# A change to a kernel

A Trainium2 kernel in raw Bass. Each change is traced through the code before it is run; then its result is given, and at the end why.

## The inputs

From the reference program:

~~~python
kernel_name = 'mk_dlrm_tower_d1_rec_r8_851d7a'
~~~

The reference program's inputs, by name, type and shape:

~~~text
dense_ctx: float32 [2048, 16]
ids: int32 [2048, 40]
tbl_0: float32 [1000, 64]
tbl_1: float32 [12500, 64]
tbl_2: float32 [1250, 64]
tbl_3: float32 [1250, 64]
tbl_4: float32 [125000, 64]
tbl_5: float32 [12500, 64]
tbl_6: float32 [12500, 64]
tbl_7: float32 [1000, 64]
tbl_8: float32 [125000, 64]
tbl_9: float32 [12500, 64]
tbl_10: float32 [1000, 64]
tbl_11: float32 [1000, 64]
tbl_12: float32 [1000, 64]
tbl_13: float32 [125000, 64]
tbl_14: float32 [1000, 64]
tbl_15: float32 [1250, 64]
tbl_16: float32 [1250, 64]
tbl_17: float32 [12500, 64]
tbl_18: float32 [1000, 64]
tbl_19: float32 [1250, 64]
tbl_20: float32 [1000, 64]
tbl_21: float32 [1000, 64]
tbl_22: float32 [1250, 64]
tbl_23: float32 [12500, 64]
tbl_24: float32 [1250, 64]
tbl_25: float32 [12500, 64]
tbl_26: float32 [12500, 64]
tbl_27: float32 [1000, 64]
tbl_28: float32 [1250, 64]
tbl_29: float32 [1000, 64]
tbl_30: float32 [1000, 64]
tbl_31: float32 [1000, 64]
tbl_32: float32 [1000, 64]
tbl_33: float32 [1000, 64]
tbl_34: float32 [1000, 64]
tbl_35: float32 [1000, 64]
tbl_36: float32 [1000, 64]
tbl_37: float32 [1000, 64]
tbl_38: float32 [1000, 64]
tbl_39: float32 [1000, 64]
W_top1: float32 [796, 512]
b_top1: float32 [512]
W_top2: float32 [512, 256]
b_top2: float32 [256]
W_top3: float32 [256, 1]
L0_rec_param: float32 [64, 780, 64]
~~~

## The kernel

This version passes the check below.

~~~python
from contextlib import ExitStack
from itertools import product
import concourse.bass as bass
import numpy as np
from concourse import mybir
F32 = mybir.dt.float32
I32 = mybir.dt.int32
ALU = mybir.AluOpType
ACT = mybir.ActivationFunctionType
AX = mybir.AxisListType
P = 128
FIELDS = 40
E = 64
B = 2048
CH = 512
NCH = B // CH
BT = CH // P
DENSE = 16
H1, H2 = 512, 256
DUOS = FIELDS // 2
KEPT = 4
ROWS = 2 * KEPT
BATCH = 4
FIELD_UNITS = []
for _m in range(1, DUOS):
    FIELD_UNITS += [("full", _m, _k) for _k in range(KEPT if _m >= KEPT else 0, _m)]
    if _m % 2:
        FIELD_UNITS.append(("diag", _m - 1, _m))
NF = len(FIELD_UNITS) // BATCH
NS = DUOS - KEPT
DVE_SUMS = [KEPT + i for i in (1, 4, 7, 10, 13, 15)]
ACT_SUMS = [m for m in range(KEPT, DUOS) if m not in DVE_SUMS]
BATCHES = []
for _j in range(NF):
    BATCHES.append(("fields", _j))
    if _j % 2 and _j // 2 < NS:
        BATCHES.append(("samples", KEPT + _j // 2))
NB = len(BATCHES)
NU = BATCH * NB
AT = {x: n for n, x in enumerate(BATCHES)}
assert NU == 200 and NF * BATCH == len(FIELD_UNITS)
QUADS = BATCH // 2
SLOTS = 16
GROUP_BATCHES = SLOTS // QUADS
FGROUPS = -(-NF // GROUP_BATCHES)
SGROUPS = NS * 2 * ROWS // P
PER_GROUP = NS // SGROUPS
GROUPS = [("fields", 0), ("fields", 1), ("samples", 0), ("fields", 2), ("fields", 3), ("samples", 1), ("fields", 4)]
NG = len(GROUPS)
GROUP_NO = {x: n for n, x in enumerate(GROUPS)}
assert NG == FGROUPS + SGROUPS and SGROUPS * PER_GROUP == NS
DENSE_ROW = 2 * (NF * QUADS - (FGROUPS - 1) * SLOTS)
assert DENSE_ROW + DENSE <= 32
RING = 3
PROD = 2 * BATCH
DPROD = 3
APROD = 6
RAW = 4
STAGE = 4
ZS = 11
TURN = 10
LEAD = 12
FLIGHT = 4
FIRST = {0: 0}
LAST = {}
for _b, (_kind, _x) in enumerate(BATCHES):
    for _i in range(BATCH):
        _u = BATCH * _b + _i
        _used = FIELD_UNITS[BATCH * _x + _i][1:] if _kind == "fields" else (_x,)
        for _d in _used:
            LAST[_d] = _u
        for _d in range(max(_used) + 1):
            FIRST.setdefault(_d, _u)
AUX_AT = {}
DUO_AT = {}
_at = -TURN
_early = min(FIRST[_d] - TURN * _d for _d in range(DUOS)) - LEAD
for _c in range(NCH):
    for _d in range(DUOS):
        _at = max(0, min(max(_at + TURN - 1, NU * _c + TURN * _d + _early), NU * _c + FIRST[_d]))
        DUO_AT[_c, _d] = _at
        AUX_AT.setdefault(_at, []).append(("duo", _c, _d))
for _c in range(NCH):
    AUX_AT.setdefault(NU * _c + BATCH * (AT["samples", 11] + 3), []).append(("turn", _c, 0))
for _c in range(NCH - 1):
    AUX_AT.setdefault(NU * (_c + 1) + BATCH, []).append(("turn", _c, 1))
    for _m, _x in zip(DVE_SUMS, [("h1", _c, 0), ("h1", _c, 1), ("h1", _c, 2), ("h1", _c, 3), ("h2", _c, 0), ("h2", _c, 1)]):
        AUX_AT.setdefault(NU * (_c + 1) + BATCH * (AT["samples", _m] + 1), []).append(_x)
    AUX_AT.setdefault(NU * (_c + 2) - 1, []).append(("y", _c, 0))
AUX = [x for at in sorted(AUX_AT) for x in AUX_AT[at]]
AUX_NO = {x: n for n, x in enumerate(AUX)}
SUM_AT = {}
for _c in range(NCH):
    for _b, (_kind, _x) in enumerate(BATCHES):
        if _kind == "fields":
            SUM_AT[NU * _c + BATCH * _b + (8 if _b + 1 < NB and BATCHES[_b + 1][0] == "samples" else 6)] = (_c, _x)
PLACE = {}
FREED = {}
_until = []
for _c in range(NCH):
    for _d in range(0, DUOS, 2):
        _free = [n for n, last in enumerate(_until) if last + RING + 1 < DUO_AT[_c, _d]]
        _n = _free[0] if _free else len(_until)
        FREED[_c, _d] = _until[_n] if _free else None
        _until[_n : _n + 1] = [NU * _c + max(LAST[_d], LAST[_d + 1])]
        PLACE[_c, _d], PLACE[_c, _d + 1] = 2 * _n, 2 * _n + 1
PLACES = 2 * len(_until)
def pair_index(r, c):
    return r * (2 * FIELDS - 1 - r) // 2 + c - r - 1
def fm_mlp_kernel(nc, dense_t, ids_t, tables, param_b, W1g, b1t, W2t, b2t, W3t, out):
    out_v = out.rearrange("(a n) o -> a (n o)", n=CH)
    with ExitStack() as ctx:
        def sb(name, shape, dt=F32):
            return ctx.enter_context(nc.sbuf_tensor(name, shape, dt))
        def sem(name):
            return ctx.enter_context(nc.semaphore(name))
        ident = sb("ident", [P, P])
        sel = sb("sel", [P, 62])
        idx = sb("idx", [P, NCH, FIELDS, BT], I32)
        kept = sb("kept", [P, 2, BT, KEPT * P])
        stage = sb("stage", [P, STAGE, BT, P])
        emb = sb("emb", [P, PLACES, CH])
        raw = sb("raw", [P, RAW, BATCH * P])
        prod = sb("prod", [P, PROD, 2, CH])
        act_prod = sb("act_prod", [P, APROD, 2, CH])
        dve_prod = sb("dve_prod", [P, DPROD, 2, CH])
        sums = sb("sums", [P, BT, NS * 2 * ROWS])
        z = sb("z", [P, ZS, CH])
        W1 = sb("W1", [P, NG, H1])
        W2 = sb("W2", [P, H1 // P, H2])
        W3 = sb("W3", [P, H2 // P])
        b1 = sb("b1", [P, H1 // P])
        b2 = sb("b2", [P, H2 // P])
        h1 = sb("h1", [P, H1 // P, CH])
        h2 = sb("h2", [P, H2 // P, CH])
        y_out = sb("y_out", [1, CH])
        ring = ctx.enter_context(nc.psum_tensor("ring", [P, RING, 2, CH], F32))
        z_ps = ctx.enter_context(nc.psum_tensor("z_ps", [P, CH], F32))
        aux = ctx.enter_context(nc.psum_tensor("aux", [P, CH], F32))
        first_idx_loaded = sem("first_idx_loaded")
        idx_loaded = sem("idx_loaded")
        consts_loaded = sem("consts_loaded")
        consts_made = sem("consts_made")
        ident_zero = sem("ident_zero")
        sel_zero = sem("sel_zero")
        pool_waited = sem("pool_waited")
        kept_gathered = [[sem(f"kept_gathered{i}_{j}") for j in range(KEPT)] for i in range(2)]
        stage_gathered = [sem(f"stage_gathered{i}") for i in range(STAGE)]
        raw_loaded = [sem(f"raw_loaded{i}") for i in range(RAW)]
        unit_ready = sem("unit_ready")
        prod_done = sem("prod_done")
        act_reduced = sem("act_reduced")
        dve_reduced = sem("dve_reduced")
        group_summed = sem("group_summed")
        z_saved = sem("z_saved")
        dense_loaded = sem("dense_loaded")
        aux_ready = sem("aux_ready")
        aux_saved = sem("aux_saved")
        tail_ready = sem("tail_ready")
        tail_saved = sem("tail_saved")
        stored = sem("stored")
        def staged(c, d):
            if d < KEPT:
                return kept[:, c % 2, :, P * d : P * d + P], kept_gathered[c % 2][d], c // 2
            n = NS * c + d - KEPT
            return stage[:, n % STAGE, :, :], stage_gathered[n % STAGE], n // STAGE
        def z_place(c, kind, g):
            return (NG * c + GROUP_NO[kind, g]) % ZS
        def z_tenant(c, kind, g):
            return (NG * c + GROUP_NO[kind, g] - ZS) // NG
        def sampled(c, m, t):
            by = DVE_SUMS if m in DVE_SUMS else ACT_SUMS
            return BT * (len(by) * c + by.index(m)) + t
        def group_end(c, by, g):
            return BT * (len(by) * c + sum(1 for m in by if m < KEPT + PER_GROUP * (g + 1)))
        def sums_of(m):
            return slice(2 * ROWS * (m - KEPT), 2 * ROWS * (m - KEPT + 1))
        block = ctx.enter_context(nc.Block())
        @block.sync
        def _(sp):
            def load_weights(n):
                if n >= RAW:
                    sp.wait_ge(unit_ready, BATCH * (n - RAW + 1))
                sp.dma_start(raw[:, n % RAW, :], param_b[n % NB]).then_inc(raw_loaded[n % RAW], 16)
            def load_dense(c):
                sp.wait_ge(z_saved, FGROUPS * (c + 1))
                sp.dma_start(
                    z[DENSE_ROW : DENSE_ROW + DENSE, z_place(c, "fields", FGROUPS - 1), :],
                    dense_t[:, CH * c : CH * c + CH],
                ).then_inc(dense_loaded, 16)
            sp.dma_start(idx[:, 0, :, :], ids_t[:, 0, :, :]).then_inc(first_idx_loaded, 16)
            for n in range(2):
                load_weights(n)
            sp.dma_start(idx[:, 1:, :, :], ids_t[:, 1:, :, :]).then_inc(idx_loaded, 16)
            for n in range(2, RAW):
                load_weights(n)
            sp.dma_start(b1[:], b1t).then_inc(consts_loaded, 16)
            sp.dma_start(b2[:], b2t).then_inc(consts_loaded, 16)
            sp.dma_start(W3[:], W3t).then_inc(consts_loaded, 16)
            sp.dma_start(W1[:], W1g).then_inc(consts_loaded, 16)
            sp.dma_start(W2[:], W2t).then_inc(consts_loaded, 16)
            for n in range(RAW, NCH * NB):
                load_weights(n)
                if n >= NB and n % NB == RAW + 1:
                    load_dense(n // NB - 1)
            load_dense(NCH - 1)
        @block.gpsimd
        def _(pool):
            pool.memset(ident[:], 0.0).then_inc(ident_zero, 1)
            pool.wait_ge(ident_zero, 1)
            pool.affine_select(
                out=ident[:], in_=ident[:], compare_op=ALU.not_equal, fill=1.0, base=0, pattern=[[-1, P]],
                channel_multiplier=1,
            ).then_inc(consts_made, 1)
            pool.wait_ge(first_idx_loaded, 16)
            pool.sem_inc(pool_waited, 1)
            for n in range(NCH * DUOS):
                c, d = divmod(n, DUOS)
                to, landed, times = staged(c, d)
                if n == DUOS:
                    pool.wait_ge(idx_loaded, 16)
                if d < KEPT:
                    if c >= 2:
                        pool.wait_ge(prod_done, NU * (c - 2) + BATCH * (AT["samples", DUOS - 1] + 1))
                else:
                    at = NS * c + d - KEPT - STAGE
                    if at >= 0:
                        pool.wait_ge(aux_ready, AUX_NO["duo", at // NS, at % NS + KEPT] + 1)
                if n:
                    _, landed_last, times_last = staged((n - 1) // DUOS, (n - 1) % DUOS)
                    pool.wait_ge(landed_last, 16 * 2 * BT * (times_last + 1))
                    pool.sem_inc(pool_waited, 1)
                for i, (f, t) in enumerate(product((2 * d, 2 * d + 1), range(BT))):
                    if i == FLIGHT:
                        pool.wait_ge(landed, 16 * (2 * BT * times + FLIGHT))
                        pool.sem_inc(pool_waited, 1)
                    pool.indirect_dma_start(
                        to[:, t, E * (f % 2) : E * (f % 2) + E], None, tables[f],
                        bass.IndirectOffsetOnAxis(ap=idx[:, c, f, t : t + 1], axis=0),
                    ).then_inc(landed, 16)
        @block.scalar
        def _(act):
            def save_aux(kind, c, n):
                act.wait_ge(aux_ready, AUX_NO[kind, c, n] + 1)
                if kind == "duo":
                    if n % 2 == 0 and FREED[c, n] is not None:
                        act.wait_ge(prod_done, FREED[c, n] + 1)
                    act.activation(emb[:, PLACE[c, n], :], aux[:], ACT.Copy).then_inc(aux_saved, 1)
                elif kind == "turn":
                    if z_tenant(c, "samples", n) >= 0:
                        act.wait_ge(aux_ready, AUX_NO["h1", z_tenant(c, "samples", n), H1 // P - 1] + 1)
                    act.activation(z[:, z_place(c, "samples", n), :], aux[:], ACT.Copy).then_inc(aux_saved, 1)
                elif kind == "h1":
                    if (c, n) == (0, 0):
                        act.wait_ge(consts_loaded, 16 * 5)
                    act.activation(h1[:, n, :], aux[:], ACT.Relu, bias=b1[:, n : n + 1]).then_inc(aux_saved, 1)
                elif kind == "h2":
                    act.activation(h2[:, n, :], aux[:], ACT.Relu, bias=b2[:, n : n + 1]).then_inc(aux_saved, 1)
                else:
                    if c:
                        act.wait_ge(stored, 16 * c)
                    act.activation(y_out[:], aux[0:1, :], ACT.Copy).then_inc(aux_saved, 1)
                    act.wait_ge(aux_saved, AUX_NO[kind, c, n] + 1)
                    act.dma_start(out_v[c : c + 1, :], y_out[:]).then_inc(stored, 16)
            def save_z(c, g):
                act.wait_ge(group_summed, FGROUPS * c + g + 1)
                if z_tenant(c, "fields", g) >= 0:
                    act.wait_ge(aux_ready, AUX_NO["h1", z_tenant(c, "fields", g), H1 // P - 1] + 1)
                act.activation(z[:, z_place(c, "fields", g), :], z_ps[:], ACT.Copy).then_inc(z_saved, 1)
            def reduce(c, m, t):
                g = (m - KEPT) // PER_GROUP
                if c:
                    act.wait_ge(aux_ready, AUX_NO["turn", c - 1, g] + 1)
                act.wait_ge(prod_done, NU * c + BATCH * AT["samples", m] + t + 1)
                for j in range(2 * ROWS):
                    at = E * (j % ROWS)
                    part = act_prod[:, sampled(c, m, t) % APROD, j // ROWS, at : at + E]
                    at = sums_of(m).start + j
                    op = act.activation(part, part, ACT.Copy, accum_out=sums[:, t, at : at + 1])
                op.then_inc(act_reduced, 1)
            for n in range(NCH * NB):
                for t in reversed(range(BT)):
                    c, b = divmod(n - 1 - t, NB)
                    if c >= 0 and BATCHES[b][0] == "samples" and BATCHES[b][1] in ACT_SUMS:
                        reduce(c, BATCHES[b][1], t)
                for u in range(BATCH * n, BATCH * n + BATCH):
                    for kind, c, i in AUX_AT.get(u, ()):
                        save_aux(kind, c, i)
                    if u in SUM_AT:
                        c, j = SUM_AT[u]
                        if j % GROUP_BATCHES == GROUP_BATCHES - 1 or j == NF - 1:
                            save_z(c, j // GROUP_BATCHES)
            last = NCH - 1
            save_z(last, FGROUPS - 1)
            act.wait_ge(tail_ready, 1)
            act.activation(z[:, z_place(last, "samples", 1), :], aux[:], ACT.Copy).then_inc(tail_saved, 1)
            for m in range(H1 // P):
                act.wait_ge(tail_ready, 1 + m + 1)
                act.activation(h1[:, m, :], ring[:, m // 2, m % 2, :], ACT.Relu, bias=b1[:, m : m + 1]).then_inc(
                    tail_saved, 1
                )
            for m in range(H2 // P):
                act.wait_ge(tail_ready, 1 + H1 // P + m + 1)
                act.activation(h2[:, m, :], ring[:, 2, m, :], ACT.Relu, bias=b2[:, m : m + 1]).then_inc(tail_saved, 1)
            act.wait_ge(tail_ready, 1 + H1 // P + H2 // P + 1)
            act.wait_ge(stored, 16 * last)
            act.activation(y_out[:], aux[0:1, :], ACT.Copy).then_inc(tail_saved, 1)
            act.wait_ge(tail_saved, 1 + H1 // P + H2 // P + 1)
            act.dma_start(out_v[last : last + 1, :], y_out[:]).then_inc(stored, 16)
            act.wait_ge(stored, 16 * NCH)
        @block.vector
        def _(dve):
            def reduce(c, m, t):
                if c and t == 0:
                    dve.wait_ge(aux_ready, AUX_NO["turn", c - 1, (m - KEPT) // PER_GROUP] + 1)
                dve.wait_ge(prod_done, NU * c + BATCH * AT["samples", m] + t + 1)
                dve.tensor_reduce(
                    sums[:, t, sums_of(m)], dve_prod[:, sampled(c, m, t) % DPROD, :, :].rearrange("p a (j e) -> p (a j) e", e=E), AX.X,
                    ALU.add,
                ).then_inc(dve_reduced, 1)
            dve.memset(sel[:], 0.0).then_inc(sel_zero, 1)
            dve.wait_ge(sel_zero, 1)
            dve.memset(sel[0:E, 30:31], 1.0).then_inc(consts_made, 1)
            dve.memset(sel[E:P, 31:32], 1.0).then_inc(consts_made, 1)
            unreduced = None
            for n in range(NCH * NU):
                c, u = divmod(n, NU)
                kind, x = BATCHES[u // BATCH]
                t = u % BATCH
                dve.wait_ge(unit_ready, n + 1)
                if kind == "fields":
                    shape, m, k = FIELD_UNITS[BATCH * x + t]
                    if shape == "full":
                        by = emb[:, PLACE[c, k] : PLACE[c, k] + 1, :].to_broadcast([P, 2, CH])
                    else:
                        by = emb[:, PLACE[c, m] : PLACE[c, m] + 2, :]
                    to = prod[:, (BATCH * (NF * c + x) + t) % PROD, :, :]
                else:
                    by = kept[:, c % 2, t : t + 1, :].to_broadcast([P, 2, CH])
                    made = sampled(c, x, t)
                    if x in ACT_SUMS:
                        if made >= APROD:
                            dve.wait_ge(act_reduced, made - APROD + 1)
                        to = act_prod[:, made % APROD, :, :]
                    else:
                        if made >= DPROD:
                            dve.wait_ge(dve_reduced, made - DPROD + 1)
                        to = dve_prod[:, made % DPROD, :, :]
                dve.tensor_tensor(to, ring[:, n % RING, :, :], by, ALU.mult).then_inc(prod_done, 1)
                if unreduced:
                    reduce(*unreduced)
                unreduced = (c, x, t) if kind == "samples" and x in DVE_SUMS else None
                if unreduced and t == BT - 1:
                    reduce(*unreduced)
                    unreduced = None
        @block.tensor
        def _(pe):
            pe.wait_ge(consts_made, 3)
            def layer1(to, c, m, groups):
                for g in groups:
                    mm = pe.matmul(
                        to, W1[:, g, P * m : P * m + P], z[:, (NG * c + g) % ZS, :], start=(g == 0), stop=(g == NG - 1)
                    )
                return mm
            def layer2(to, m, groups):
                for g in groups:
                    mm = pe.matmul(
                        to, W2[:, g, P * m : P * m + P], h1[:, g, :], start=(g == 0), stop=(g == H1 // P - 1)
                    )
                return mm
            def layer3(to):
                for g in range(H2 // P):
                    mm = pe.matmul(to, W3[:, g : g + 1], h2[:, g, :], start=(g == 0), stop=(g == H2 // P - 1))
                return mm
            def turn_sums(c, g):
                pe.wait_ge(act_reduced, group_end(c, ACT_SUMS, g))
                pe.wait_ge(dve_reduced, group_end(c, DVE_SUMS, g))
                for t in range(BT):
                    mm = pe.transpose(aux[:, P * t : P * t + P], sums[:, t, P * g : P * g + P], ident[:])
                return mm
            def spare_bank(kind, c, n):
                no = AUX_NO[kind, c, n]
                if no:
                    pe.wait_ge(aux_saved, no)
                if kind == "duo":
                    source, landed, times = staged(c, n)
                    pe.wait_ge(landed, 16 * 2 * BT * (times + 1))
                    for t in range(BT):
                        mm = pe.transpose(aux[:, P * t : P * t + P], source[:, t, :], ident[:])
                elif kind == "turn":
                    mm = turn_sums(c, n)
                elif kind == "h1":
                    if n == 0:
                        pe.wait_ge(consts_loaded, 16 * 5)
                        pe.wait_ge(dense_loaded, 16 * (c + 1))
                    mm = layer1(aux[:], c, n, range(NG))
                elif kind == "h2":
                    mm = layer2(aux[:], n, range(H1 // P))
                else:
                    mm = layer3(aux[0:1, :])
                mm.then_inc(aux_ready, 1)
            def make_unit(n):
                c, u = divmod(n, NU)
                kind, x = BATCHES[u // BATCH]
                t = u % BATCH
                at = n // BATCH
                if t == 0:
                    pe.wait_ge(raw_loaded[at % RAW], 16 * (at // RAW + 1))
                newest = max([d for d in range(DUOS) if FIRST[d] == u], default=0)
                if newest:
                    pe.wait_ge(aux_saved, AUX_NO["duo", c, newest] + 1)
                if n >= RING:
                    pe.wait_ge(prod_done, n - RING + 1)
                if kind == "fields":
                    shape, m, k = FIELD_UNITS[BATCH * x + t]
                    odd = m if shape == "full" else k
                    w = raw[:, at % RAW, P * t : P * t + P]
                    pe.matmul(ring[:, n % RING, 0, :], w[0:E], emb[0:E, PLACE[c, m], :], start=True, stop=True)
                    pe.matmul(
                        ring[:, n % RING, 1, :], w[E:P], emb[E:P, PLACE[c, odd], :], start=True, stop=True
                    ).then_inc(unit_ready, 1)
                else:
                    columns = emb[:, PLACE[c, x], P * t : P * t + P]
                    pe.matmul(ring[:, n % RING, 0, :], columns[0:E], raw[0:E, at % RAW, :], start=True, stop=True)
                    pe.matmul(
                        ring[:, n % RING, 1, :], columns[E:P], raw[E:P, at % RAW, :], start=True, stop=True
                    ).then_inc(unit_ready, 1)
            def sum_batch(c, j):
                pe.wait_ge(prod_done, NU * c + BATCH * (AT["fields", j] + 1))
                g = j // GROUP_BATCHES
                if j % GROUP_BATCHES == 0 and c + g:
                    pe.wait_ge(z_saved, FGROUPS * c + g)
                for i in range(QUADS):
                    slot = (QUADS * j + i) % SLOTS
                    for q in range(4):
                        mm = pe.matmul(
                            z_ps[32 * q : 32 * q + 32, :], sel[:, 30 - 2 * slot : 62 - 2 * slot],
                            prod[:, (BATCH * (NF * c + j) + 2 * i + q // 2) % PROD, q % 2, :],
                            start=(slot == 0), stop=(slot == SLOTS - 1 or (j == NF - 1 and i == QUADS - 1)),
                        )
                if j % GROUP_BATCHES == GROUP_BATCHES - 1 or j == NF - 1:
                    mm.then_inc(group_summed, 1)
            for n in range(NCH * NU):
                for kind, c, i in AUX_AT.get(n, ()):
                    spare_bank(kind, c, i)
                make_unit(n)
                if n in SUM_AT:
                    sum_batch(*SUM_AT[n])
            last = NCH - 1
            sum_batch(last, NF - 1)
            pe.wait_ge(aux_saved, len(AUX))
            turn_sums(last, SGROUPS - 1).then_inc(tail_ready, 1)
            pe.wait_ge(z_saved, FGROUPS * NCH - 1)
            for m in range(H1 // P):
                layer1(ring[:, m // 2, m % 2, :], last, m, range(NG - 2))
            pe.wait_ge(tail_saved, 1)
            pe.wait_ge(dense_loaded, 16 * NCH)
            for m in range(H1 // P):
                layer1(ring[:, m // 2, m % 2, :], last, m, range(NG - 2, NG)).then_inc(tail_ready, 1)
            for m in range(H2 // P):
                if m == 0:
                    for g in range(H1 // P):
                        pe.wait_ge(tail_saved, 1 + g + 1)
                        mm = layer2(ring[:, 2, m, :], m, [g])
                else:
                    mm = layer2(ring[:, 2, m, :], m, range(H1 // P))
                mm.then_inc(tail_ready, 1)
            pe.wait_ge(tail_saved, 1 + H1 // P + H2 // P)
            layer3(aux[0:1, :]).then_inc(tail_ready, 1)
def kernel(**inputs):
    import concourse.bacc as bacc
    from concourse.bass_utils import run_bass_kernel_spmd
    nc = bacc.Bacc("TRN2", target_bir_lowering=False, num_devices=1)
    W = {k: np.asarray(v) for k, v in inputs.items()}
    param = W["L0_rec_param"]
    param_b = np.zeros((NB, 2, E, BATCH, 2, E), param.dtype)
    W1g = np.zeros((P, NG, H1), W["W_top1"].dtype)
    for b, (kind, x) in enumerate(BATCHES):
        for i, side in product(range(BATCH), range(2)):
            if kind == "samples":
                for h in range(2):
                    r, c = 2 * i + h, 2 * x + side
                    param_b[b, side, :, i, h] = param[:, pair_index(r, c)]
                    g, row = divmod(2 * ROWS * (x - KEPT) + ROWS * side + r, P)
                    W1g[row, GROUP_NO["samples", g]] = W["W_top1"][pair_index(r, c)]
                continue
            shape, m, k = FIELD_UNITS[BATCH * x + i]
            q, j = divmod(2 * (BATCH * x + i) + side, 4)
            g, slot = divmod(q, SLOTS)
            for h in range(2):
                row = 32 * j + 2 * slot + h
                if shape == "full":
                    r, c = 2 * k + h, 2 * m + side
                    param_b[b, side, :, i, h] = param[:, pair_index(r, c)]
                elif side == 0 and h == 1:
                    r, c = 2 * m, 2 * m + 1
                    param_b[b, side, :, i, h] = param[:, pair_index(r, c)].T
                elif side == 1 and h == 0:
                    r, c = 2 * k, 2 * k + 1
                    param_b[b, side, :, i, h] = param[:, pair_index(r, c)]
                else:
                    continue
                W1g[row, GROUP_NO["fields", g]] = W["W_top1"][pair_index(r, c)]
    W1g[DENSE_ROW : DENSE_ROW + DENSE, NG - 1] = W["W_top1"][-DENSE:]
    arrays = {
        "dense_t": np.ascontiguousarray(W["dense_ctx"].T),
        "ids_t": np.ascontiguousarray(W["ids"].reshape(NCH, BT, P, FIELDS).transpose(2, 0, 3, 1)),
        "param_b": param_b.reshape(NB, P, BATCH * P),
        "W1g": W1g,
        "b1t": np.ascontiguousarray(W["b_top1"].reshape(H1 // P, P).T),
        "W2t": np.ascontiguousarray(W["W_top2"].reshape(H1 // P, P, H2).transpose(1, 0, 2)),
        "b2t": np.ascontiguousarray(W["b_top2"].reshape(H2 // P, P).T),
        "W3t": np.ascontiguousarray(W["W_top3"].reshape(H2 // P, P).T),
    }
    for f in range(FIELDS):
        arrays[f"tbl_{f}"] = np.ascontiguousarray(W[f"tbl_{f}"])
    ap = {
        name: nc.dram_tensor(name, a.shape, mybir.dt.from_np(a.dtype), kind="ExternalInput").ap()
        for name, a in arrays.items()
    }
    out = nc.dram_tensor("out", (B, 1), F32, kind="ExternalOutput").ap()
    tables = [ap[f"tbl_{f}"] for f in range(FIELDS)]
    fm_mlp_kernel(
        nc, ap["dense_t"], ap["ids_t"], tables, ap["param_b"], ap["W1g"], ap["b1t"], ap["W2t"], ap["b2t"], ap["W3t"],
        out,
    )
    r = run_bass_kernel_spmd(nc, [arrays], core_ids=[0])
    return r.results[0]["out"]
~~~

## The check

Each version is built for the chip and then run in the instruction-level simulator with its race detector on. The run must end, and the outputs must be finite and agree with the reference within bounds. A version can fail by a data race, a semaphore race, a deadlock, NaN or inf, wrong values, a read of memory that it has not written, or a refusal by the build. The simulator fills memory that was never written with NaN and refuses most reads of bytes that still belong to an earlier tile.

## Change 1, to the kernel above

~~~diff
--- before.py
+++ after.py
@@ -18,23 +18,31 @@
 DENSE = 16
 H1, H2 = 512, 256
 DUOS = FIELDS // 2
-KEPT = 4
-ROWS = 2 * KEPT
+ROWS = 8
+ROW_DUOS = ROWS // 2
+HALVES = 2
+KEPT = HALVES * ROW_DUOS
 BATCH = 4
+SAMPLES = []
+for _m in range(ROW_DUOS, DUOS):
+    SAMPLES.append((_m, 0))
+    if _m >= 12:
+        SAMPLES.append((_m, 1))
 FIELD_UNITS = []
 for _m in range(1, DUOS):
-    FIELD_UNITS += [("full", _m, _k) for _k in range(KEPT if _m >= KEPT else 0, _m)]
+    _from = ROW_DUOS * sum(1 for _x, _h in SAMPLES if _x == _m)
+    FIELD_UNITS += [("full", _m, _k) for _k in range(_from, _m)]
     if _m % 2:
         FIELD_UNITS.append(("diag", _m - 1, _m))
 NF = len(FIELD_UNITS) // BATCH
-NS = DUOS - KEPT
-DVE_SUMS = [KEPT + i for i in (1, 4, 7, 10, 13, 15)]
-ACT_SUMS = [m for m in range(KEPT, DUOS) if m not in DVE_SUMS]
+NS = len(SAMPLES)
+DVE_SUMS = [i for i in range(NS) if i % 8 in (1, 4, 6)]
+ACT_SUMS = [i for i in range(NS) if i not in DVE_SUMS]
 BATCHES = []
 for _j in range(NF):
     BATCHES.append(("fields", _j))
-    if _j % 2 and _j // 2 < NS:
-        BATCHES.append(("samples", KEPT + _j // 2))
+    if _j and _j <= NS:
+        BATCHES.append(("samples", _j - 1))
 NB = len(BATCHES)
 NU = BATCH * NB
 AT = {x: n for n, x in enumerate(BATCHES)}
@@ -45,28 +53,30 @@
 FGROUPS = -(-NF // GROUP_BATCHES)
 SGROUPS = NS * 2 * ROWS // P
 PER_GROUP = NS // SGROUPS
-GROUPS = [("fields", 0), ("fields", 1), ("samples", 0), ("fields", 2), ("fields", 3), ("samples", 1), ("fields", 4)]
+GROUPS = [("fields", 0), ("samples", 0), ("fields", 1), ("samples", 1), ("fields", 2), ("samples", 2), ("fields", 3)]
 NG = len(GROUPS)
 GROUP_NO = {x: n for n, x in enumerate(GROUPS)}
 assert NG == FGROUPS + SGROUPS and SGROUPS * PER_GROUP == NS
 DENSE_ROW = 2 * (NF * QUADS - (FGROUPS - 1) * SLOTS)
 assert DENSE_ROW + DENSE <= 32
+SUM_PLACES = 2
 RING = 3
-PROD = 2 * BATCH
-DPROD = 3
+PROD = 7
+DPROD = 4
 APROD = 6
 RAW = 4
 STAGE = 4
-ZS = 11
+ZS = 9
 TURN = 10
 LEAD = 12
 FLIGHT = 4
+HASTY = 11
 FIRST = {0: 0}
 LAST = {}
 for _b, (_kind, _x) in enumerate(BATCHES):
     for _i in range(BATCH):
         _u = BATCH * _b + _i
-        _used = FIELD_UNITS[BATCH * _x + _i][1:] if _kind == "fields" else (_x,)
+        _used = FIELD_UNITS[BATCH * _x + _i][1:] if _kind == "fields" else SAMPLES[_x][:1]
         for _d in _used:
             LAST[_d] = _u
         for _d in range(max(_used) + 1):
@@ -81,19 +91,31 @@
         DUO_AT[_c, _d] = _at
         AUX_AT.setdefault(_at, []).append(("duo", _c, _d))
 for _c in range(NCH):
-    AUX_AT.setdefault(NU * _c + BATCH * (AT["samples", 11] + 3), []).append(("turn", _c, 0))
+    for _g in range(SGROUPS if _c < NCH - 1 else SGROUPS - 1):
+        _at = NU * _c + BATCH * (AT["samples", PER_GROUP * (_g + 1) - 1] + 6)
+        AUX_AT.setdefault(_at, []).append(("turn", _c, _g))
 for _c in range(NCH - 1):
-    AUX_AT.setdefault(NU * (_c + 1) + BATCH, []).append(("turn", _c, 1))
-    for _m, _x in zip(DVE_SUMS, [("h1", _c, 0), ("h1", _c, 1), ("h1", _c, 2), ("h1", _c, 3), ("h2", _c, 0), ("h2", _c, 1)]):
-        AUX_AT.setdefault(NU * (_c + 1) + BATCH * (AT["samples", _m] + 1), []).append(_x)
-    AUX_AT.setdefault(NU * (_c + 2) - 1, []).append(("y", _c, 0))
+    for _b, _x in ((9, "h1"), (13, "h1"), (19, "h1"), (23, "h1"), (29, "h2"), (35, "h2"), (41, "y")):
+        _n = sum(1 for x in AUX_AT.values() for y in x if y[:2] == (_x, _c))
+        AUX_AT.setdefault(NU * (_c + 1) + BATCH * _b + 2, []).append((_x, _c, _n))
 AUX = [x for at in sorted(AUX_AT) for x in AUX_AT[at]]
 AUX_NO = {x: n for n, x in enumerate(AUX)}
 SUM_AT = {}
+REDUCE_AT = {}
 for _c in range(NCH):
     for _b, (_kind, _x) in enumerate(BATCHES):
         if _kind == "fields":
-            SUM_AT[NU * _c + BATCH * _b + (8 if _b + 1 < NB and BATCHES[_b + 1][0] == "samples" else 6)] = (_c, _x)
+            SUM_AT[NU * _c + BATCH * _b + 6] = (_c, _x)
+        elif _x in DVE_SUMS:
+            for _t in range(BATCH):
+                REDUCE_AT[NU * _c + BATCH * _b + 1 + BATCH * _t] = (_c, _x, _t)
+ACT_AT = {}
+_at = 0
+for _c in range(NCH):
+    for _i in ACT_SUMS:
+        for _t in range(BATCH):
+            _at = max(_at + 3, 4 * (NB * _c + AT["samples", _i] + 1) + 2 * _t)
+            ACT_AT.setdefault(_at // 4, []).append((_c, _i, _t))
 PLACE = {}
 FREED = {}
 _until = []
@@ -117,14 +139,14 @@
         ident = sb("ident", [P, P])
         sel = sb("sel", [P, 62])
         idx = sb("idx", [P, NCH, FIELDS, BT], I32)
-        kept = sb("kept", [P, 2, BT, KEPT * P])
+        kept = sb("kept", [P, 2, HALVES, BT, ROW_DUOS * P])
         stage = sb("stage", [P, STAGE, BT, P])
         emb = sb("emb", [P, PLACES, CH])
         raw = sb("raw", [P, RAW, BATCH * P])
         prod = sb("prod", [P, PROD, 2, CH])
         act_prod = sb("act_prod", [P, APROD, 2, CH])
         dve_prod = sb("dve_prod", [P, DPROD, 2, CH])
-        sums = sb("sums", [P, BT, NS * 2 * ROWS])
+        sums = sb("sums", [P, BT, SUM_PLACES * P])
         z = sb("z", [P, ZS, CH])
         W1 = sb("W1", [P, NG, H1])
         W2 = sb("W2", [P, H1 // P, H2])
@@ -133,7 +155,7 @@
         b2 = sb("b2", [P, H2 // P])
         h1 = sb("h1", [P, H1 // P, CH])
         h2 = sb("h2", [P, H2 // P, CH])
-        y_out = sb("y_out", [1, CH])
+        y_out = h1[0:1, 0, :]
         ring = ctx.enter_context(nc.psum_tensor("ring", [P, RING, 2, CH], F32))
         z_ps = ctx.enter_context(nc.psum_tensor("z_ps", [P, CH], F32))
         aux = ctx.enter_context(nc.psum_tensor("aux", [P, CH], F32))
@@ -161,20 +183,26 @@
         stored = sem("stored")
         def staged(c, d):
             if d < KEPT:
-                return kept[:, c % 2, :, P * d : P * d + P], kept_gathered[c % 2][d], c // 2
-            n = NS * c + d - KEPT
+                at = P * (d % ROW_DUOS)
+                return kept[:, c % 2, d // ROW_DUOS, :, at : at + P], kept_gathered[c % 2][d], c // 2
+            n = (DUOS - KEPT) * c + d - KEPT
             return stage[:, n % STAGE, :, :], stage_gathered[n % STAGE], n // STAGE
         def z_place(c, kind, g):
             return (NG * c + GROUP_NO[kind, g]) % ZS
         def z_tenant(c, kind, g):
             return (NG * c + GROUP_NO[kind, g] - ZS) // NG
-        def sampled(c, m, t):
-            by = DVE_SUMS if m in DVE_SUMS else ACT_SUMS
-            return BT * (len(by) * c + by.index(m)) + t
+        def sampled(c, i, t):
+            by = DVE_SUMS if i in DVE_SUMS else ACT_SUMS
+            return BT * (len(by) * c + by.index(i)) + t
         def group_end(c, by, g):
-            return BT * (len(by) * c + sum(1 for m in by if m < KEPT + PER_GROUP * (g + 1)))
-        def sums_of(m):
-            return slice(2 * ROWS * (m - KEPT), 2 * ROWS * (m - KEPT + 1))
+            return BT * (len(by) * c + sum(1 for i in by if i < PER_GROUP * (g + 1)))
+        def sums_place(c, g):
+            return P * ((SGROUPS * c + g) % SUM_PLACES)
+        def sums_of(c, i):
+            at = sums_place(c, i // PER_GROUP) + 2 * ROWS * (i % PER_GROUP)
+            return slice(at, at + 2 * ROWS)
+        def sums_tenant(c, i):
+            return divmod(SGROUPS * c + i // PER_GROUP - SUM_PLACES, SGROUPS)
         block = ctx.enter_context(nc.Block())
         @block.sync
         def _(sp):
@@ -221,17 +249,18 @@
                     pool.wait_ge(idx_loaded, 16)
                 if d < KEPT:
                     if c >= 2:
-                        pool.wait_ge(prod_done, NU * (c - 2) + BATCH * (AT["samples", DUOS - 1] + 1))
-                else:
-                    at = NS * c + d - KEPT - STAGE
+                        pool.wait_ge(prod_done, NU * (c - 2) + BATCH * (AT["samples", NS - 1] + 1))
+                else:
+                    at = (DUOS - KEPT) * c + d - KEPT - STAGE
                     if at >= 0:
-                        pool.wait_ge(aux_ready, AUX_NO["duo", at // NS, at % NS + KEPT] + 1)
+                        at = divmod(at, DUOS - KEPT)
+                        pool.wait_ge(aux_ready, AUX_NO["duo", at[0], at[1] + KEPT] + 1)
                 if n:
                     _, landed_last, times_last = staged((n - 1) // DUOS, (n - 1) % DUOS)
                     pool.wait_ge(landed_last, 16 * 2 * BT * (times_last + 1))
                     pool.sem_inc(pool_waited, 1)
                 for i, (f, t) in enumerate(product((2 * d, 2 * d + 1), range(BT))):
-                    if i == FLIGHT:
+                    if i == FLIGHT and n >= HASTY:
                         pool.wait_ge(landed, 16 * (2 * BT * times + FLIGHT))
                         pool.sem_inc(pool_waited, 1)
                     pool.indirect_dma_start(
@@ -253,36 +282,34 @@
                 elif kind == "h1":
                     if (c, n) == (0, 0):
                         act.wait_ge(consts_loaded, 16 * 5)
+                    elif n == 0:
+                        act.wait_ge(stored, 16 * c)
                     act.activation(h1[:, n, :], aux[:], ACT.Relu, bias=b1[:, n : n + 1]).then_inc(aux_saved, 1)
                 elif kind == "h2":
                     act.activation(h2[:, n, :], aux[:], ACT.Relu, bias=b2[:, n : n + 1]).then_inc(aux_saved, 1)
                 else:
-                    if c:
-                        act.wait_ge(stored, 16 * c)
-                    act.activation(y_out[:], aux[0:1, :], ACT.Copy).then_inc(aux_saved, 1)
+                    act.activation(y_out, aux[0:1, :], ACT.Copy).then_inc(aux_saved, 1)
                     act.wait_ge(aux_saved, AUX_NO[kind, c, n] + 1)
-                    act.dma_start(out_v[c : c + 1, :], y_out[:]).then_inc(stored, 16)
+                    act.dma_start(out_v[c : c + 1, :], y_out).then_inc(stored, 16)
             def save_z(c, g):
                 act.wait_ge(group_summed, FGROUPS * c + g + 1)
                 if z_tenant(c, "fields", g) >= 0:
                     act.wait_ge(aux_ready, AUX_NO["h1", z_tenant(c, "fields", g), H1 // P - 1] + 1)
                 act.activation(z[:, z_place(c, "fields", g), :], z_ps[:], ACT.Copy).then_inc(z_saved, 1)
-            def reduce(c, m, t):
-                g = (m - KEPT) // PER_GROUP
-                if c:
-                    act.wait_ge(aux_ready, AUX_NO["turn", c - 1, g] + 1)
-                act.wait_ge(prod_done, NU * c + BATCH * AT["samples", m] + t + 1)
+            def reduce(c, i, t):
+                tenant = sums_tenant(c, i)
+                if tenant[0] >= 0:
+                    act.wait_ge(aux_ready, AUX_NO["turn", tenant[0], tenant[1]] + 1)
+                act.wait_ge(prod_done, NU * c + BATCH * AT["samples", i] + t + 1)
                 for j in range(2 * ROWS):
                     at = E * (j % ROWS)
-                    part = act_prod[:, sampled(c, m, t) % APROD, j // ROWS, at : at + E]
-                    at = sums_of(m).start + j
+                    part = act_prod[:, sampled(c, i, t) % APROD, j // ROWS, at : at + E]
+                    at = sums_of(c, i).start + j
                     op = act.activation(part, part, ACT.Copy, accum_out=sums[:, t, at : at + 1])
                 op.then_inc(act_reduced, 1)
             for n in range(NCH * NB):
-                for t in reversed(range(BT)):
-                    c, b = divmod(n - 1 - t, NB)
-                    if c >= 0 and BATCHES[b][0] == "samples" and BATCHES[b][1] in ACT_SUMS:
-                        reduce(c, BATCHES[b][1], t)
+                for x in ACT_AT.get(n, ()):
+                    reduce(*x)
                 for u in range(BATCH * n, BATCH * n + BATCH):
                     for kind, c, i in AUX_AT.get(u, ()):
                         save_aux(kind, c, i)
@@ -291,9 +318,13 @@
                         if j % GROUP_BATCHES == GROUP_BATCHES - 1 or j == NF - 1:
                             save_z(c, j // GROUP_BATCHES)
             last = NCH - 1
+            for n in range(NCH * NB, max(ACT_AT) + 1):
+                for x in ACT_AT.get(n, ()):
+                    reduce(*x)
             save_z(last, FGROUPS - 1)
             act.wait_ge(tail_ready, 1)
-            act.activation(z[:, z_place(last, "samples", 1), :], aux[:], ACT.Copy).then_inc(tail_saved, 1)
+            act.wait_ge(stored, 16 * last)
+            act.activation(z[:, z_place(last, "samples", SGROUPS - 1), :], aux[:], ACT.Copy).then_inc(tail_saved, 1)
             for m in range(H1 // P):
                 act.wait_ge(tail_ready, 1 + m + 1)
                 act.activation(h1[:, m, :], ring[:, m // 2, m % 2, :], ACT.Relu, bias=b1[:, m : m + 1]).then_inc(
@@ -303,26 +334,23 @@
                 act.wait_ge(tail_ready, 1 + H1 // P + m + 1)
                 act.activation(h2[:, m, :], ring[:, 2, m, :], ACT.Relu, bias=b2[:, m : m + 1]).then_inc(tail_saved, 1)
             act.wait_ge(tail_ready, 1 + H1 // P + H2 // P + 1)
-            act.wait_ge(stored, 16 * last)
-            act.activation(y_out[:], aux[0:1, :], ACT.Copy).then_inc(tail_saved, 1)
+            act.activation(y_out, aux[0:1, :], ACT.Copy).then_inc(tail_saved, 1)
             act.wait_ge(tail_saved, 1 + H1 // P + H2 // P + 1)
-            act.dma_start(out_v[last : last + 1, :], y_out[:]).then_inc(stored, 16)
+            act.dma_start(out_v[last : last + 1, :], y_out).then_inc(stored, 16)
             act.wait_ge(stored, 16 * NCH)
         @block.vector
         def _(dve):
-            def reduce(c, m, t):
-                if c and t == 0:
-                    dve.wait_ge(aux_ready, AUX_NO["turn", c - 1, (m - KEPT) // PER_GROUP] + 1)
-                dve.wait_ge(prod_done, NU * c + BATCH * AT["samples", m] + t + 1)
-                dve.tensor_reduce(
-                    sums[:, t, sums_of(m)], dve_prod[:, sampled(c, m, t) % DPROD, :, :].rearrange("p a (j e) -> p (a j) e", e=E), AX.X,
-                    ALU.add,
-                ).then_inc(dve_reduced, 1)
+            def reduce(c, i, t):
+                tenant = sums_tenant(c, i)
+                if t == 0 and tenant[0] >= 0:
+                    dve.wait_ge(aux_ready, AUX_NO["turn", tenant[0], tenant[1]] + 1)
+                dve.wait_ge(prod_done, NU * c + BATCH * AT["samples", i] + t + 1)
+                made = dve_prod[:, sampled(c, i, t) % DPROD, :, :].rearrange("p a (j e) -> p (a j) e", e=E)
+                dve.tensor_reduce(sums[:, t, sums_of(c, i)], made, AX.X, ALU.add).then_inc(dve_reduced, 1)
             dve.memset(sel[:], 0.0).then_inc(sel_zero, 1)
             dve.wait_ge(sel_zero, 1)
             dve.memset(sel[0:E, 30:31], 1.0).then_inc(consts_made, 1)
             dve.memset(sel[E:P, 31:32], 1.0).then_inc(consts_made, 1)
-            unreduced = None
             for n in range(NCH * NU):
                 c, u = divmod(n, NU)
                 kind, x = BATCHES[u // BATCH]
@@ -336,7 +364,7 @@
                         by = emb[:, PLACE[c, m] : PLACE[c, m] + 2, :]
                     to = prod[:, (BATCH * (NF * c + x) + t) % PROD, :, :]
                 else:
-                    by = kept[:, c % 2, t : t + 1, :].to_broadcast([P, 2, CH])
+                    by = kept[:, c % 2, SAMPLES[x][1], t : t + 1, :].to_broadcast([P, 2, CH])
                     made = sampled(c, x, t)
                     if x in ACT_SUMS:
                         if made >= APROD:
@@ -347,12 +375,8 @@
                             dve.wait_ge(dve_reduced, made - DPROD + 1)
                         to = dve_prod[:, made % DPROD, :, :]
                 dve.tensor_tensor(to, ring[:, n % RING, :, :], by, ALU.mult).then_inc(prod_done, 1)
-                if unreduced:
-                    reduce(*unreduced)
-                unreduced = (c, x, t) if kind == "samples" and x in DVE_SUMS else None
-                if unreduced and t == BT - 1:
-                    reduce(*unreduced)
-                    unreduced = None
+                if n in REDUCE_AT:
+                    reduce(*REDUCE_AT[n])
         @block.tensor
         def _(pe):
             pe.wait_ge(consts_made, 3)
@@ -376,7 +400,7 @@
                 pe.wait_ge(act_reduced, group_end(c, ACT_SUMS, g))
                 pe.wait_ge(dve_reduced, group_end(c, DVE_SUMS, g))
                 for t in range(BT):
-                    mm = pe.transpose(aux[:, P * t : P * t + P], sums[:, t, P * g : P * g + P], ident[:])
+                    mm = pe.transpose(aux[:, P * t : P * t + P], sums[:, t, sums_place(c, g) : sums_place(c, g) + P], ident[:])
                 return mm
             def spare_bank(kind, c, n):
                 no = AUX_NO[kind, c, n]
@@ -420,7 +444,7 @@
                         ring[:, n % RING, 1, :], w[E:P], emb[E:P, PLACE[c, odd], :], start=True, stop=True
                     ).then_inc(unit_ready, 1)
                 else:
-                    columns = emb[:, PLACE[c, x], P * t : P * t + P]
+                    columns = emb[:, PLACE[c, SAMPLES[x][0]], P * t : P * t + P]
                     pe.matmul(ring[:, n % RING, 0, :], columns[0:E], raw[0:E, at % RAW, :], start=True, stop=True)
                     pe.matmul(
                         ring[:, n % RING, 1, :], columns[E:P], raw[E:P, at % RAW, :], start=True, stop=True
@@ -479,9 +503,10 @@
         for i, side in product(range(BATCH), range(2)):
             if kind == "samples":
                 for h in range(2):
-                    r, c = 2 * i + h, 2 * x + side
+                    m, half = SAMPLES[x]
+                    r, c = ROWS * half + 2 * i + h, 2 * m + side
                     param_b[b, side, :, i, h] = param[:, pair_index(r, c)]
-                    g, row = divmod(2 * ROWS * (x - KEPT) + ROWS * side + r, P)
+                    g, row = divmod(2 * ROWS * x + ROWS * side + 2 * i + h, P)
                     W1g[row, GROUP_NO["samples", g]] = W["W_top1"][pair_index(r, c)]
                 continue
             shape, m, k = FIELD_UNITS[BATCH * x + i]
~~~

### Trace

1. Hunks in order.
- Constants: `KEPT` 8, `HALVES` 2, `SAMPLES` replaces the duo-indexed sample batches. New `NF`, `NS`, `DVE_SUMS`, `ACT_SUMS`, `BATCHES`.
- `GROUPS` reordered; `PROD` 8→7, `DPROD` 3→4, `ZS` 11→9, `SUM_PLACES`, `HASTY`.
- `AUX_AT` turn/h1/h2/y positions; `SUM_AT` fixed at +6; `REDUCE_AT`, `ACT_AT`.
- `kept` gains a half axis, `sums` becomes two places, `y_out` becomes `h1[0:1, 0, :]`.
- Helper functions, pool waits, ACT and DVE reduces, `stored` waits, transpose source, host packing.

2. Counts. `SAMPLES` holds 16 + 8 = 24 entries. Field units: m=1..3 give 6, m=4..11 give 28, m=12..19 give 60, and 10 diagonals: 104, so NF=26. NB=26+24=50 and NU=200, so the assert holds. FGROUPS=4, SGROUPS=24*16/128=3, PER_GROUP=8, NG=7. DENSE_ROW=2*(52-48)=8, and 8+16≤32. Samples i sits at batch 2i+2; fields j≥2 at batch 2j-1.

3. Coverage of pairs. `_from` is 0, 4 or 8 for m<4, m<12 and the rest. Half h covers rows 8h..8h+7. The host uses `r = ROWS*half + 2*i + h`; DVE multiplies by `kept[:, c % 2, SAMPLES[x][1], ...]`, whose column 64*(2i+h) holds that field. The `W1g` row is 16*(x%8)+8*side+2i+h in group x//8, the same order as `sums_of`. The values agree.

4. Does SBUF hold it? `PLACES` needs a hand run. FIRST[d]-10d has its minimum -54 at d=9, so `_early` is -66. DUO_AT for c=0 is 0,0,2,4,8,12,14,20,28,36,45,54,...,126; c=1 starts at 135, then 144, 154,...,324. LAST per pair is 5,7,61,63,181,183,189,191,197,199. Chunk 0 takes six pairs of places, chunk 1 adds three at 135, 154 and 174, and later ones reuse. PLACES=18, or 36864 bytes.
Bytes: ident 512, sel 248, idx 2560, kept 32768, stage 8192, emb 36864, raw 8192, prod 28672, act_prod 24576, dve_prod 16384, sums 4096, z 18432, W1 14336, W2 4096, W3+b1+b2 32, h1 8192, h2 4096. Sum 212248. The Trainium skill's SBUF page leaves about 208 KiB (about 212,800 bytes) after the descriptor scratch. Some 600 bytes remain, and padding four small tensors to 32 bytes costs 72. It fits, narrowly.

5. `PROD = 7`: is a slot overwritten before its sum? Field unit f reuses the slot of f-7, so t=3 of batch j overwrites t=0 of j-1. The tightest case is adjacent batches. Fields 0 is units 0..3, summed after `make_unit(6)`; unit 7 (f=7) overwrites f=0. DVE waits unit_ready 8, incremented by a matmul issued after that sum; the TensorE page says matmuls complete in program order. Chunk edge: fields 25 at 196..199 is summed after unit 202, and unit 203 reuses its t=0. Then unit 207 reuses fields 0 t=0, summed at 206. For the last chunk 802 lies outside the loop, and `sum_batch(last, NF - 1)` covers it.

6. DVE reduces. DVE samples i=1,4,6,9,... sit at least 16 units apart. `REDUCE_AT` keys are 4b+1, +5, +9, +13, so no key collides; the last is 600+184+13=797<800. Slot t of `dve_prod` is reduced by 4b+13, before the next write at 4b+16. The wait for `made - DPROD + 1` is met by DVE's own earlier instruction.

7. ACT reduces. i=0: 12,15,18,21; i=2: 28..37; i=3: 40..49; i=7: 68..77; i=15: 132..141; i=23: 196..205. Could DVE wait for a slot that ACT releases only later? i=3 t=3 is unit 35, made 11, needing made 5 = i2 t1, placed at 31, ACT batch 7. i=16 t=3 (unit 139) needs i15 t1 at 135, ACT batch 33, ahead of that batch's saves. i=19 t=3 (unit 163) needs 159. Each earlier ACT item needs only earlier PE positions, so no cycle forms. Last chunk: 796,799,802,805 give batches 199,199,200,201, and the added loop runs 200 and 201.

8. `sums` with two places. Turns stand at 88, 152 and 216. DVE group 0 ends at 69, ACT group 0 at 77; group 1 ACT at 141; group 2 DVE at 197, ACT at 205. All precede their turns. Tenants: (0, g2)→(0,0); (1,g0)→(0,1); (1,g1)→(0,2), whose turn at 216 precedes samples at 272; (3,g2)→(3,0), which is in AUX. DVE waits only at t==0, but the later t follow in its queue. Turn (3,2) is never looked up, as the largest tenant is (3,0).

9. AUX list: h1 at +38,+54,+78,+94, h2 at +118,+142, y at +166. `_n` counts before insertion, giving h1 0..3, h2 0,1, y 0. Turn (c,2) at 216 precedes h1 at 238. PE and ACT use the same dictionary order.

10. `ZS = 9`. Chunk 1 f1 has index 9, place 0, saved at 322, and waits for h1(0,3) at 294. Chunk 1 s0 is index 8, a fresh place, at 288. Chunk 2 s0 is index 15, tenant index 6 of chunk 0; f1 is index 16, tenant chunk 1, saved at 522 after 494. Chunk 3 f1 at 722 follows 694. `dense_loaded` waits for z_saved 4(c+1), met at +202, before h1 at +238.

11. `y_out` over `h1`. The y copy waits aux_ready for layer 3, so all layer 2 reads of h1 are finished. Next, h1(c,0) waits `stored, 16 * c`, the full count of y(c-1); the other h1 columns are disjoint from it. The tail waits 48 before it writes h1[0], and the final y waits for tail_ready 8, after layer 2. Each store is issued after the previous count was met, so the counts do not mix.

12. Pool. Stage n=12c+d-8; reuse waits for the duo four before: c=1,d=8 gives at=8→(0,16). Kept reuse waits for prod_done 196+200(c-2), while the duo is at 334. `HASTY` drops the midway wait for n<11; those duos fill fresh memory, and the next duo still waits for `16*2*BT*(times+1)`, all eight gathers. About 1024 descriptor pairs are outstanding at most; the debugging page warns of carveout overflow, but 16 KiB × 16 partitions at 16 B holds 16384 descriptors on each side (tx and rx), all DMA engines together.

13. Kept readers on DVE: samples 0 comes after duo 4, samples 9 (half 1) after duo 12, so PE waited for duos 0..7 to land and saved them earlier, and unit_ready carries it. `emb` reuse: place 0 is retaken at 14 after `prod_done` 6, issued long before.

14. Tail. z_saved 15 covers f0..f2 of chunk 3; `range(NG - 2)` reads f0,s0,f1,s1,f2, with s0,s1 under aux_saved len(AUX). Groups 5 and 6 are s2 (tail_saved 1) and f3 (dense_loaded 64). Ring reuse follows prod_done 800.

15. Weighing. No ordering fault, missing pair or cycle was found. The riskiest new access is the y row inside `h1`, closed by `elif n == 0: act.wait_ge(stored, 16 * c)` and the tail's moved wait. The thin SBUF margin of some 500 bytes is the remaining doubt, followed by the dropped flight wait. The forecast is a pass.

Verdict before the run: it passes the check (chance of passing: 88 in 100).

### Result

The version passed the check. It also gave the right result on a Trainium2 chip.

## Why change 1 passed

A near version failed with a data race:

~~~text
RaceCondition: Single-core race (core 0)
WRITE(act_prod) without proper synchronization with prior op WRITE(act_prod) which is Activation instruction #468, but this WRITE is only synchronized with Activation instructions through #467.
Prior Instruction I-3270 : ACT Activation wait:S[prod_done]>=92 out=[dt.float32@act_prod_set+3072:[[6144, 128], [1, 64]], dt.float32@sums_set+928:[[1024, 128], [1, 1]]] in=[dt.float32@act_prod_set+3072:[[6144, 128], [1, 64]], 0, 1, 0] func=ActivationFunctionType.Copy 
[cut]
~~~

From that version to this one:

~~~diff
--- before.py
+++ after.py
@@ -110,4 +110,11 @@
             for _t in range(BATCH):
                 REDUCE_AT[NU * _c + BATCH * _b + 1 + BATCH * _t] = (_c, _x, _t)
+ACT_AT = {}
+_at = 0
+for _c in range(NCH):
+    for _i in ACT_SUMS:
+        for _t in range(BATCH):
+            _at = max(_at + 3, 4 * (NB * _c + AT["samples", _i] + 1) + 2 * _t)
+            ACT_AT.setdefault(_at // 4, []).append((_c, _i, _t))
 PLACE = {}
 FREED = {}
@@ -302,8 +309,6 @@
                 op.then_inc(act_reduced, 1)
             for n in range(NCH * NB):
-                for t in reversed(range(BT)):
-                    c, b = divmod(n - 1 - t, NB)
-                    if c >= 0 and BATCHES[b][0] == "samples" and BATCHES[b][1] in ACT_SUMS:
-                        reduce(c, BATCHES[b][1], t)
+                for x in ACT_AT.get(n, ()):
+                    reduce(*x)
                 for u in range(BATCH * n, BATCH * n + BATCH):
                     for kind, c, i in AUX_AT.get(u, ()):
@@ -314,9 +319,7 @@
                             save_z(c, j // GROUP_BATCHES)
             last = NCH - 1
-            for n in range(NB, NB + BT):
-                for t in reversed(range(BT)):
-                    b = n - 1 - t
-                    if b < NB and BATCHES[b][0] == "samples" and BATCHES[b][1] in ACT_SUMS:
-                        reduce(last, BATCHES[b][1], t)
+            for n in range(NCH * NB, max(ACT_AT) + 1):
+                for x in ACT_AT.get(n, ()):
+                    reduce(*x)
             save_z(last, FGROUPS - 1)
             act.wait_ge(tail_ready, 1)
~~~

ACT releases `act_prod` slots by a bare count. DVE waits `act_reduced, made - APROD + 1`, which protects a slot only if ACT reduces in `made` order.

The near version's loop reduced sample t of batch b at n = b+1+t. Samples now sit two batches apart. For i=10 (batch 22) and i=11 (batch 24), n=25 ran i=10 t=2, then i=11 t=0 (made 28). Only n=26 ran i=10 t=3 (made 27). Count 28 was therefore reached with made 27 unreduced.

The message fits: `prod_done` >= 92 is unit 91, batch 22 t=3. Offset 3072 is slot 3 = 27 % 6. Sums offset 928 is 768+128+32, column j=0. The unnamed later WRITE is likely the DVE product made 33 (i=13, t=1), the next user of slot 3, which waits for 28.

`_at = max(_at + 3, ...)` only grows, so `ACT_AT` lists reduces in `made` order: i=10 at 92..101, i=11 at 104..113.

In the earlier passing kernel samples were three batches apart. t=3 of one and t=0 of the next met at the same n, and `reversed(range(BT))` put t=3 first.

The rule, that a count must name the same completions its waiter assumes, comes from the code and the message.

The trace in hindsight. The forecast was right. Step 7 decided it in part: it lists positions in `made` order (28..37, then 40..49) and rules out a cycle. It asks only whether DVE waits too long, never whether count k means product k-1 is reduced, which is the fault the near version had. No step's conclusion is false, but step 13 words one thing wrongly: PE only waits for the duos and transposes them into `aux`, and ACT saves them to `emb`. The result settles the build-space doubt (212248 bytes by the trace's sum, plus 72 padding, against about 212,800). It also shows that this version ran with the midway flight wait dropped for n below `HASTY`, in the simulator and on the chip. The near version on a chip: not run.

To carry over. When work units move closer together and one counting semaphore frees ring slots, list the consumer's actual issue order across neighbouring batches and check that the k-th increment still belongs to the k-th product.
